# A change to a kernel

A Trainium2 kernel in raw Bass. Each change is traced through the code before it is run; then its result is given, and at the end why.

## The inputs

From the reference program:

~~~python
kernel_name = 'mk_gps_d2_gnn_r16_1dc33a'
~~~

The reference program's inputs, by name, type and shape:

~~~text
x: float32 [3125, 256]
src: int32 [50000]
dst: int32 [50000]
edge_attr_4: float32 [50000, 4]
edge_attr_8: float32 [50000, 8]
node_vec1: float32 [3125, 1]
L0_gnn_W1: float32 [256, 256]
L0_gnn_b1: float32 [256]
L0_gnn_W2: float32 [256, 256]
L0_gnn_b2: float32 [256]
L0_gnn_W_ih: float32 [768, 256]
L0_gnn_b_ih: float32 [768]
L0_gnn_W_hh: float32 [768, 256]
L0_gnn_b_hh: float32 [768]
L0_mix_wq: float32 [256, 256]
L0_mix_bq: float32 [256]
L0_mix_wk: float32 [256, 256]
L0_mix_bk: float32 [256]
L0_mix_wv: float32 [256, 256]
L0_mix_bv: float32 [256]
L0_mix_wo: float32 [256, 256]
L0_mix_bo: float32 [256]
L0_ffn_router_w1: float32 [256, 128]
L0_ffn_router_b1: float32 [128]
L0_ffn_router_w2: float32 [128, 6]
L0_ffn_router_b2: float32 [6]
L0_ffn_expert_w1: float32 [6, 256, 256]
L0_ffn_expert_b1: float32 [6, 256]
L0_ffn_expert_w2: float32 [6, 256, 256]
L0_ffn_expert_b2: float32 [6, 256]
L0_ffn_expert_w3: float32 [6, 256, 256]
L0_ffn_expert_b3: float32 [6, 256]
L1_gnn_W_sc0: float32 [64, 64]
L1_gnn_W_sc1: float32 [64, 64]
L1_gnn_W_lin1_0: float32 [64, 64]
L1_gnn_W_lin1_1: float32 [64, 64]
L1_gnn_fc_w0: float32 [8, 64]
L1_gnn_fc_w1: float32 [64, 256]
L1_gnn_W_lin2_0: float32 [128, 64]
L1_gnn_W_lin2_1: float32 [128, 64]
L1_mix_w_qkv: float32 [256, 1536]
L1_mix_w_out: float32 [512, 256]
L1_mix_b_out: float32 [256]
L1_ffn_router_w: float32 [8, 256]
L1_ffn_w1: float32 [8, 682, 256]
L1_ffn_w2: float32 [8, 256, 682]
L1_ffn_w3: float32 [8, 682, 256]
~~~

## The kernel

This version passes the check below. Parts that the changes do not touch are left out, as marked.

~~~python
from contextlib import ExitStack
import numpy as np
import concourse.bass as bass
from concourse import mybir
F32 = mybir.dt.float32
F32R = mybir.dt.float32r
BF16 = mybir.dt.bfloat16
I16 = mybir.dt.int16
I32 = mybir.dt.int32
U32 = mybir.dt.uint32
ALU = mybir.AluOpType
ACT = mybir.ActivationFunctionType
AX = mybir.AxisListType.X
N, D = 3125, 256
RT, NT = 100, 32
GT, NG = 4, 8
GC = RT * GT
NP = RT * NT
LASTROWS = N - RT * (NT - 1)
KD = D // 128
EC, NCH = 125, 400
UC = 4
NU = NCH // UC
ITC = 2 * UC
NIT = NU // 2
UE = UC * EC
# ... lines 27 to 36 stand in the diff
EXACT = 256
STEPS = 6
EPS = 1e-5
HEADS0, DH0 = 8, 32
HEADS1, DH1 = 8, 64
INNER = HEADS1 * DH1
E0, E1, HID1 = 6, 8, 682
HCH = [(k * 128, min(128, HID1 - k * 128)) for k in range((HID1 + 127) // 128)]
TOP = 2
NBLK = (NP * TOP + E1 * 127) // 128
NBLK += NBLK % 2
MUL = 64
NEG = -1e30
START = 16
def wait_alone(eng, sem, value, passed):
    eng.wait_ge(sem, START + value)
    eng.sem_inc(passed, 1)
def build(nc, A, out, debug=None):
    top = ExitStack()
    names = [0]
    held = []
    def sems(*wanted):
        got = [nc.alloc_semaphore(name=n) for n in wanted]
        engines = (nc.gpsimd, nc.sync, nc.scalar, nc.vector, nc.tensor)
        for n, (sem, name) in enumerate(zip(got, wanted)):
            if "gathered" not in name:
                engines[n % len(engines)].sem_inc(sem, START)
        nc.all_engine_barrier()
        held.extend(got)
        return got
    def phase(f, *args):
        f(nc, *args)
        if held:
            nc.clear_and_free_semaphores(held)
            held.clear()
            nc.all_engine_barrier()
    def sb(ctx, name, shape, dt=F32):
        names[0] += 1
        return ctx.enter_context(nc.sbuf_tensor(f"{name}_{names[0]}", shape, dt))
    with top:
        x_rows = sb(top, "x_rows", [RT, NT, D])
        ident = sb(top, "ident", [128, 128])
        iota_w = sb(top, "iota_w", [EC, W])
        src_t = sb(top, "src_t", [EC, NCH], I32)
        rel0 = sb(top, "rel0", [EC, NCH])
        base_row = sb(top, "base_row", [1, NU], I32)
        rounds_t = sb(top, "rounds_t", [1, 1], I32)
        eps_t = sb(top, "eps_t", [128, 1])
        crowded_t = sb(top, "crowded_t", [1, 1], I32)
        bank = [top.enter_context(nc.psum_tensor(f"bank{k}", [128, 512], F32)) for k in range(8)]
        h_dram = nc.dram_tensor("h_dram", (NP, D), F32).ap()
# ... lines 88 to 95 stand in the diff
              base_dram, span_dram, ea8_dram)
        tables = (src_t, rel0, base_row, rounds_t, iota_w)
        with ExitStack() as ctx:
            nf = sb(ctx, "nf", [128, KD, NP])
            phase(norm_transpose, "n0", sems, sb, x_rows, ident, eps_t, bank, nf, False)
            with ExitStack() as ctx_mix:
# ... lines 102 to 108 stand in the diff
        if debug == "l0a":
            return store_rows(nc, sems, x_rows, out)
        with ExitStack() as ctx:
            xt = sb(ctx, "xt", [128, KD, NP])
            phase(norm_transpose, "n1", sems, sb, x_rows, ident, eps_t, bank, xt, False)
            phase(expert_mlp, A, sems, sb, bank, xt, x_rows)
        if debug == "l0":
            return store_rows(nc, sems, x_rows, out)
        with ExitStack() as ctx:
            xt = sb(ctx, "xt", [128, KD, NP])
            wcomb = sb(ctx, "wcomb", [128, KD, D])
            phase(norm_transpose, "n2", sems, sb, x_rows, ident, eps_t, bank, xt, True)
            phase(galerkin_and_nodes, A, sems, sb, bank, xt, wcomb, h_dram)
            phase(edge_convolution, A, sems, sb, bank, tables, ident, xt, wcomb, x_rows, h_dram, ea8_dram)
        if debug == "l1a":
            return store_rows(nc, sems, x_rows, out)
        with ExitStack() as ctx:
# ... lines 126 to 129 left out
            slot_i = sb(ctx, "slot_i", [RT, NT, TOP], I32)
            expert_i = sb(ctx, "expert_i", [1, NBLK], I32)
            with ExitStack() as ctx_w:
# ... lines 133 to 135 left out
                with ExitStack() as ctx_xt:
                    xt = sb(ctx_xt, "xt", [128, KD, NP])
                    phase(norm_transpose, "n3", sems, sb, x_rows, ident, eps_t, bank, xt, False, (mean_var, rstd),
                          lambda sp: load_experts(sp, A, w13, w2, w_in))
                    phase(route, "r1", A, sems, sb, bank, xt, False, E1, ("rw1",), (), None, picked, weight)
                phase(dispatch, sems, sb, bank, x_rows, mean_var, rstd, picked, slot_i, expert_i, x_slots)
                phase(expert_swiglu, sems, sb, bank, ident, expert_i, x_slots, y_slots, w13, w2, w_in)
            phase(combine, sems, sb, x_rows, slot_i, weight, y_slots)
        store_rows(nc, sems, x_rows, out)
def store_rows(nc, sems, x_rows, out):
    stored, = sems("out_stored")
    with nc.Block() as block:
        @block.sync
        def _(sp):
            sp.dma_start(out[0:RT * (NT - 1), :].rearrange("(t p) d -> p t d", p=RT),
                         x_rows[:, 0:NT - 1, :]).then_inc(stored, 16)
            sp.dma_start(out[RT * (NT - 1):N, :], x_rows[0:LASTROWS, NT - 1, :]).then_inc(stored, 16)
            sp.wait_ge(stored, START + 32)
def setup(nc, A, sems, sb, x_rows, ident, iota_w, src_t, rel0, base_row, rounds_t, eps_t,
          base_dram, span_dram, ea8_dram):
    (x_in, edges_in, ident_zero, ident_done, iota_done, conv, mm_done, mm_stored, bc_loaded,
# ... lines 157 to 160 left out
    with ExitStack() as ctx:
        dst_t = sb(ctx, "dst_t", [EC, NCH], I32)
        dst_f = sb(ctx, "dst_f", [EC, NCH])
        dst_c = sb(ctx, "dst_c", [NU, UE], I32)
        dst_cf = sb(ctx, "dst_cf", [NU, UE])
        lo = sb(ctx, "lo", [NU, 1])
        hi = sb(ctx, "hi", [NU, 1])
# ... lines 168 to 174 left out
        iota_i = sb(ctx, "iota_i", [EC, W], I32)
        ea = sb(ctx, "ea", [128, NCH * EC // EP])
        ea_parts = [sb(ctx, f"ea_part{m}", [128, NCH * EC // EP], F32R) for m in range(PARTS)]
        with nc.Block() as block:
            @block.scalar
            def _(act):
                act.dma_start(ea[:, :], A["ea8"].rearrange("a (p n) -> (a p) n", p=EP)).then_inc(ea_in, 16)
                act.wait_ge(ea_in, START + 16)
                nc.scalar.activation(ea_parts[0][:, :], ea[:, :], ACT.Copy).then_inc(ea_high, 1)
                for at, part, ready in ((0, 0, ea_high), (16, 0, ea_high), (8, 1, ea_low)):
                    act.wait_ge(ready, START + 1)
                    act.dma_start(ea8_dram[at:at + 8, :].rearrange("a (p n) -> (a p) n", p=EP), ea_parts[part][:, :].bitcast(F32))\
                       .then_inc(ea_stored, 16)
                act.wait_ge(ea_stored, START + 48)
            @block.sync
            def _(sp):
                sp.dma_start(dst_t[:, :], A["dst_t"]).then_inc(edges_in, 16)
                sp.dma_start(dst_c[:, :], A["dst_c"]).then_inc(edges_in, 16)
                sp.dma_start(src_t[:, :], A["src_t"]).then_inc(edges_in, 16)
                sp.dma_start(x_rows[:, :, :], A["x_rows"]).then_inc(x_in, 16)
                sp.wait_ge(mm_done, START + 1)
                sp.dma_start(base_dram.rearrange("(p j) -> p j", j=1), lo[:, :]).then_inc(mm_stored, 16)
# ... lines 197 to 203 left out
            def _(pool):
                nc.gpsimd.memset(ident[:, :], 0.0).then_inc(ident_zero, 1)
                nc.gpsimd.iota(iota_i[:, :], pattern=[[1, W]], base=0, channel_multiplier=0).then_inc(iota_done, 1)
                nc.gpsimd.iota(starts_i[:, :], pattern=[[W, MAXROUNDS]], base=0, channel_multiplier=0).then_inc(iota_done, 1)
                pool.wait_ge(ident_zero, START + 1)
                nc.gpsimd.affine_select(out=ident[:, :], in_=ident[:, :], compare_op=ALU.not_equal, fill=1.0,
                                        base=0, pattern=[[-1, 128]], channel_multiplier=1).then_inc(ident_done, 1)
            @block.vector
            def _(dve):
                nc.vector.memset(eps_t[:, :], EPS)
                dve.wait_ge(iota_done, START + 2)
                nc.vector.tensor_copy(iota_w[:, :], iota_i[:, :])
                nc.vector.tensor_copy(starts[:, :], starts_i[:, :]).then_inc(conv, 1)
                dve.wait_ge(edges_in, START + 48)
                nc.vector.tensor_copy(dst_f[:, :], dst_t[:, :]).then_inc(conv, 1)
                nc.vector.tensor_copy(dst_cf[:, :], dst_c[:, :]).then_inc(conv, 1)
# ... lines 220 to 238 left out
def norm_transpose(nc, tag, sems, sb, x_rows, ident, eps_t, bank, xt, by_vector, keep=None, prefetch=None):
# ... lines 240 to 251 left out
                def _(sp):
                    prefetch(sp)
# ... lines 254 to 280 left out
            def _(pe):
                with pe.Fori(0, NG) as g:
                    for j in range(GT):
                        pe.wait_ge(normed[j], START + g + 1)
                        pe.wait_ge(copied[j], START + g)
                        for k in range(KD):
                            ins = nc.tensor.transpose(bank[j][:, k * RT:(k + 1) * RT], xn[:, j, k * 128:(k + 1) * 128],
                                                      ident[0:RT, 0:RT])
                        ins.then_inc(turned[j], 1)
            @block.scalar
            def _(act):
                act.wait_ge(aggr_done, START + 1)
                nc.scalar.activation(std[:, :], mv[:, :, 1], ACT.Sqrt, bias=eps_t[0:RT, :], scale=1.0).then_inc(std_done, 1)
                with act.Fori(0, NG) as g:
                    for j in range(GT):
                        act.wait_ge(turned[j], START + g + 1)
                        nc.scalar.activation(xt[:, :, bass.ds(g * GC + j * RT, RT)],
                                             bank[j][:, 0:KD * RT].rearrange("p (k r) -> p k r", k=KD),
                                             ACT.Copy).then_inc(copied[j], 1)
def linear_attention(nc, A, sems, sb, bank, xt, mix):
# ... lines 301 to 304 left out
    NH = 128 // DH0
    with ExitStack() as ctx:
# ... lines 307 to 319 left out
        ones = sb(ctx, "ones", [RT, 128])
        zeros = sb(ctx, "zeros", [1, 512])
# ... lines 322 to 328 left out
        with nc.Block() as block:
            @block.sync
            def _(sp):
                for t, name in ((wkv, "wkv0"), (wq, "wq0"), (wo, "wo0")):
                    sp.dma_start(t[:, :, :], A[name].rearrange("(k p) n -> p k n", p=128)).then_inc(w_in, 16)
                for t, name in ((bk_bc, "L0_mix_bk"), (bv_bc, "L0_mix_bv")):
                    sp.dma_start(t[:, :], A[name].rearrange("(o n) -> o n", o=1).broadcast_to((RT, D))).then_inc(w_in, 16)
                for t, name in ((bq, "L0_mix_bq_t"), (bo, "L0_mix_bo_t")):
                    sp.dma_start(t[:, :], A[name]).then_inc(w_in, 16)
            @block.gpsimd
            def _(pool):
# ... lines 340 to 345 left out
                nc.gpsimd.affine_select(out=row_bias[:, 1:2], in_=row_bias[:, 1:2], compare_op=ALU.is_ge, fill=NEG,
                                        base=LASTROWS - 1, pattern=[[0, 1]], channel_multiplier=-1).then_inc(mask_done, 1)
# ... lines 348 to 351 left out
            def _(pe):
# ... lines 353 to 355 left out
                with pe.Fori(0, NG) as g:
# ... lines 357 to 363 left out
                    for j in range(GT):
# ... lines 365 to 372 left out
                        ins.then_inc(acc_mm, 1)
                nc.tensor.matmul(acc[:, :], zeros[:, 0:128], zeros[:, :], start=False, stop=True,
                                 skip_group_check=True).then_inc(zero_mm, 1)
                pe.wait_ge(bd_done, START + 1)
                with pe.Fori(0, NG) as g:
                    cols = bass.ds(g * GC, GC)
# ... lines 379 to 399 left out
            def _(dve):
                dve.wait_ge(w_in, START + 16 * 7)
                dve.wait_ge(mask_done, START + 6)
                def keys(g, last):
                    for j in range(GT):
                        n = g * GT + j
                        dve.wait_ge(kv_mm, START + n + 1)
                        dve.wait_ge(acc_mm, START + g * GT)
# ... lines 408 to 423 left out
                for f in range(KD):
                    for h in range(NH):
                        s = slice(h * DH0, (h + 1) * DH0)
# ... lines 427 to 429 left out
                with dve.Fori(0, NG) as g:
# ... lines 431 to 440 left out
                    for f in range(KD):
# ... lines 442 to 448 left out
                        ins = nc.vector.tensor_tensor(o_t[:, f, :], bank[2 + f][:, 0:GC], dn[:, f, :], ALU.mult)
                    ins.then_inc(o_done, 1)
            @block.scalar
            def _(act):
# ... lines 453 to 458 left out
                with act.Fori(0, NG) as g:
                    for f in range(KD):
                        n = g * KD + f
                        act.wait_ge(nd_mm, START + g * KD)
                        act.wait_ge(q_mm, START + n + 1)
                        act.wait_ge(qm_done, START + n + 1)
                        nc.scalar.activation(qr[:, f, :], bank[f][:, 0:GC], ACT.Relu, bias=bq[:, f:f + 1], scale=1.0)\
                          .then_inc(qr_done, 1)
                        nc.scalar.activation(qm[:, f, :], qm[:, f, :], ACT.Exp).then_inc(qe_done, 1)
                    for f in range(KD):
                        n = g * KD + f
# ... lines 470 to 665 stand in the diff
         "w_in bias t1_mm t1 h_mm h high low split w_high w_split nf_high nf_low msg_low a_in a chunk_mm msg "
         "r_mm hn_mm xn_mm z_mm r hn_used t n z blend nf passed").split()))
    NH = KT // HB
    AHEAD = 2
    HH = HN // 2
    with ExitStack() as ctx:
        w1 = sb(ctx, "w1", [128, KD, D])
        w2 = sb(ctx, "w2", [128, KD, D])
        wih = [sb(ctx, f"wih{m}", [128, KD, 3 * D], F32R) for m in range(PARTS)]
# ... lines 675 to 684 left out
        parts = sb(ctx, "parts", [128, PARTS, KT, D], F32R)
        stage = sb(ctx, "stage", [128, HB, D], F32R)
        a_cols = sb(ctx, "a_cols", [128, KT, GC], BF16)
# ... lines 688 to 692 left out
        with nc.Block() as block:
            @block.sync
            def _(sp):
                crowded = sp.value_load(crowded_t[0:1, 0:1], min_val=0, max_val=1)
                with sp.If(crowded < 1):
# ... lines 698 to 701 left out
                    sp.dma_start(b2_bc[:, :], A["L0_gnn_b2"].rearrange("(o n) -> o n", o=1).broadcast_to((128, D)))\
                      .then_inc(w_in, 16)
                    with sp.Fori(0, STEPS) as s:
                        with sp.Fori(0, NG) as g:
                            sp.wait_ge(a_done, START + (s * NG + g) * NH)
                            sp.dma_start(a_cols[:, :, :], a_dram[bass.ds(g, 1), :, :, :].rearrange("o p k c -> (o p) k c"))\
                              .then_inc(a_in, 16)
                    sp.wait_ge(a_done, START + STEPS * NG * NH)
                    sp.dma_start(a_cols[:, :, :], a_dram[0, :, :, :]).then_inc(a_in, 16)
            @block.gpsimd
            def _(pool):
                crowded = pool.value_load(crowded_t[0:1, 0:1], min_val=0, max_val=1)
# ... lines 714 to 726 left out
            def _(pe):
                crowded = pe.value_load(crowded_t[0:1, 0:1], min_val=0, max_val=1)
                with pe.If(crowded < 1):
                    pe.wait_ge(w_in, START + 16 * 8)
                    pe.wait_ge(w_split, START + 2)
                    with pe.Fori(0, STEPS) as s:
# ... lines 733 to 752 left out
                        with pe.Fori(0, NG // 2) as i:
                            for b in range(2):
                                n = s * NG + i * 2 + b
                                pe.wait_ge(msg_low, START + n * KD)
                                for c in range(NH):
                                    wide = a_wide[(b * NH + c) % 2]
                                    pe.wait_ge(split, START + s * NH + c + 1)
# ... lines 760 to 791 left out
            def _(dve):
                crowded = dve.value_load(crowded_t[0:1, 0:1], min_val=0, max_val=1)
                with dve.If(crowded < 1):
# ... lines 795 to 807 left out
                    with dve.Fori(0, STEPS) as s:
# ... lines 809 to 819 left out
                        with dve.Fori(0, NG // 2) as i:
                            for b in range(2):
                                g = i * 2 + b
                                cols = bass.ds(g * GC, GC)
# ... lines 824 to 887 left out
def gated_graph_by_edges(nc, A, sems, sb, bank, tables, nf, h_dram, crowded_t):
    src_t, rel0, base_row, rounds_t, iota_w = tables
# ... lines 890 to 896 left out
    with ExitStack() as ctx:
# ... lines 898 to 908 left out
        base = sb(ctx, "base", [1, NU], I32)
        idx = sb(ctx, "idx", [EC, 2, UC], I32)
        rows = [sb(ctx, f"rows{j}", [EC, D]) for j in range(ITC)]
        hot = sb(ctx, "hot", [EC, 2, UC, W])
# ... lines 913 to 930 left out
        with nc.Block() as block:
# ... lines 932 to 974 left out
            def _(pe):
                crowded = pe.value_load(crowded_t[0:1, 0:1], min_val=0, max_val=1)
                with pe.If(crowded > 0):
# ... lines 978 to 981 left out
                    with pe.Fori(0, STEPS) as s:
                        wait_alone(pe, nf_done, s * NG, passed)
                        with pe.Fori(0, NG) as g:
                            q = s * NG + g
                            cols = bass.ds(g * GC, GC)
# ... lines 987 to 1000 left out
                        with pe.Fori(0, rounds) as r:
                            wait_alone(pe, reset, pe.snap(resets, min_val=0, max_val=STEPS * MAXROUNDS), passed)
                            with pe.Fori(0, NIT) as i:
                                its = count(pe, reg)
                                for b in range(2):
                                    pe.wait_ge(hot_ready[b], START + its + i + 1)
                                    pe.wait_ge(added, START + (its + i) * 2)
                                    for j in range(UC):
                                        pe.wait_ge(gathered[b * UC + j], i * 16 + 16)
                                        for k in range(KD):
                                            ins = nc.tensor.matmul(p_sum[b][:, k * W:(k + 1) * W],
                                                                   rows[b * UC + j][:, k * 128:(k + 1) * 128],
                                                                   hot[:, b, j, :], start=(j == 0 and k == 0), stop=(j == UC - 1),
                                                                   skip_group_check=True)
# ... lines 1015 to 1018 left out
                        with pe.Fori(0, NG) as g:
                            cols = bass.ds(g * GC, GC)
# ... lines 1021 to 1037 left out
            def _(dve):
                crowded = dve.value_load(crowded_t[0:1, 0:1], min_val=0, max_val=1)
                with dve.If(crowded > 0):
# ... lines 1041 to 1045 left out
                    with dve.Fori(0, STEPS) as s:
# ... lines 1047 to 1057 left out
                        with dve.Fori(0, rounds) as r:
                            wait_alone(dve, tab, dve.snap(tabs, min_val=0, max_val=1 << 20), passed)
                            with dve.Fori(0, NIT) as i:
# ... lines 1061 to 1068 left out
                                for b in range(2):
                                    at = dve.value_load(base[0:1, bass.ds(i * 2 + b, 1)], min_val=0, max_val=NP)
# ... lines 1071 to 1134 left out
            def _(act):
                with act.Fori(0, NG) as g:
                    for j in range(GT):
                        t = g * GT + j
                        act.wait_ge(turned, START + t - 1)
                        nc.scalar.activation(s_t[:, j % 2, :, :], a_t[:, :, bass.ds(t * RT, RT)], ACT.Copy).then_inc(staged, 1)
# ... lines 1141 to 1151 left out
            def _(dve):
                with dve.Fori(0, NG) as g:
                    for j in range(GT):
                        dve.wait_ge(turned, START + g * GT + j + 1)
                        row = x_rows[:, bass.ds(g * GT + j, 1), :].rearrange("p a d -> p (a d)")
                        nc.vector.tensor_tensor(row, row, bank[j][0:RT, 0:D], ALU.add).then_inc(added, 1)
def route(nc, tag, A, sems, sb, bank, xt, hidden, count, w_names, b_names, gates=None, picked=None, wt=None):
    (w_in, hid_mm, hid_done, lg_mm, lg_done, step, ex_done, staged, top_done, gate_done) = sems(*(f"{tag}_{s}" for s in (
        "w_in hid_mm hid lg_mm lg step exp staged top gate").split()))
# ... lines 1161 to 1171 left out
        at = sb(ctx, "at", [RT, NT, 8], U32)
        at_f = sb(ctx, "at_f", [RT, NT, 8]) if picked is None else picked
        iota_i = sb(ctx, "iota8i", [RT, 8], I32)
# ... lines 1175 to 1179 left out
            def _(sp):
                sp.wait_ge(step, START + 1)
                sp.dma_start(w1[:, :, :], A[w_names[0]].rearrange("(k p) n -> p k n", p=128)).then_inc(w_in, 16)
                if hidden:
                    sp.dma_start(w2[:, :], A[w_names[1]]).then_inc(w_in, 16)
                    sp.dma_start(b1[:, :], A[b_names[0]].rearrange("(p o) -> p o", o=1)).then_inc(w_in, 16)
                    sp.dma_start(b2[:, 0:count], A[b_names[1]].rearrange("(o n) -> o n", o=1).broadcast_to((RT, count)))\
                      .then_inc(w_in, 16)
            @block.gpsimd
            def _(pool):
                nc.gpsimd.iota(iota_i[:, :], pattern=[[1, 8]], base=0, channel_multiplier=0).then_inc(staged, 1)
# ... lines 1191 to 1229 left out
                def then(ins):
                    n[0] += 1
                    ins.then_inc(step, 1)
                    dve.wait_ge(step, START + n[0])
# ... lines 1234 to 1291 left out
        ones = sb(ctx, "ones", [1, RT])
# ... lines 1293 to 1296 left out
            def _(sp):
                for t, name in zip(w, ("L0_ffn_expert_w1", "L0_ffn_expert_w2", "L0_ffn_expert_w3")):
                    for e in range(E0):
                        sp.dma_start(t[:, e, :, :], A[name][e].rearrange("(k p) n -> p k n", p=128)).then_inc(w_in, 16)
                for t, name in ((b1, "L0_ffn_expert_b1_t"), (b2, "L0_ffn_expert_b2_t")):
                    sp.dma_start(t[:, :, :], A[name]).then_inc(w_in, 16)
                sp.dma_start(b3[:, :, :], A["L0_ffn_expert_b3"].rearrange("(o e) n -> o e n", o=1)).then_inc(w_in, 16)
# ... lines 1304 to 1383 left out
        zeros = sb(ctx, "zeros", [1, 512])
# ... lines 1385 to 1559 left out
    src_t, rel0, base_row, rounds_t, iota_w = tables
# ... lines 1561 to 1573 left out
        base = sb(ctx, "base", [1, NU], I32)
# ... lines 1575 to 1586 left out
        hot = sb(ctx, "hot", [EC, 2, UC, 4, W])
# ... lines 1588 to 1789 left out
                def split(q, b):
                    dve.wait_ge(silu_done, START + q + 1)
                    dve.wait_ge(w_mm, START + q * UC - UC)
                    nc.vector.tensor_copy(hid[:, b, :], hid_raw[:, b, :]).then_inc(hid_high, 1)
                    dve.wait_ge(hid_high, START + q + 1)
                    nc.vector.tensor_tensor(hid[64:, b, :], hid_raw[64:, b, :], hid[64:, b, :], ALU.subtract).then_inc(hid_done, 1)
# ... lines 1796 to 1887 left out
        before = sb(ctx, "before", [RT, RT])
        ones = sb(ctx, "ones", [RT, RT])
# ... lines 1890 to 1893 left out
        ends = [sb(ctx, f"ends{c}", [RT, 8]) for c in range(2)]
# ... lines 1895 to 1925 left out
            def _(pe):
                pe.wait_ge(iota_done, START + 2)
                pe.wait_ge(step, START + 9)
                nc.tensor.matmul(p_before[0:RT, 0:8], before[:, :], sums[1][:, NT - 1, :], start=True, stop=True)
                nc.tensor.matmul(p_all[0:RT, 0:8], ones[:, :], sums[1][:, NT - 1, :], start=True, stop=True).then_inc(mm, 1)
# ... lines 1931 to 1933 left out
                def then(ins):
                    n[0] += 1
                    ins.then_inc(step, 1)
                    dve.wait_ge(step, START + n[0])
# ... lines 1938 to 1986 left out
def expert_swiglu(nc, sems, sb, bank, ident, expert_i, x_slots, y_slots, w13, w2, w_in):
    (x_in_0, x_in_1, xt_mm, xt_done, h1_mm, h3_mm, s_done, g_done, gt_mm, gt_done, y_mm, y_done, y_out_0, y_out_1, passed) = sems(*(
        "e_" + s for s in "x_in_0 x_in_1 xt_mm xt h1_mm h3_mm s g gt_mm gt y_mm y y_out_0 y_out_1 passed".split()))
    x_in, y_out = (x_in_0, x_in_1), (y_out_0, y_out_1)
    NH = len(HCH)
# ... lines 1992 to 2215 left out
def kernel(**inputs):
# ... lines 2217 to 2220 left out
    args = {k[3:]: nc.dram_tensor(k, v.shape, mybir.dt.from_np(v.dtype), kind="ExternalInput").ap()
# ... lines 2222 to 2226 left out
~~~

## The check

Each version is built for the chip and then run in the instruction-level simulator with its race detector on. The run must end, and the outputs must be finite and agree with the reference within bounds. A version can fail by a data race, a semaphore race, a deadlock, NaN or inf, wrong values, a read of memory that it has not written, or a refusal by the build. The simulator fills memory that was never written with NaN and refuses most reads of bytes that still belong to an earlier tile.

## Change 1, to the kernel above

~~~diff
--- before.py
+++ after.py
@@ -27,10 +27,13 @@
 W = 80
 MAXROUNDS = -(-N // W)
 NW_COLS = NP + W
-PC = 2
-NPAIR = NCH // PC
 KT = NP // 128
-KB = 5
+DH, HALVES = 20, 2
+DW = DH * HALVES
+NDT = NP // DW
+TT = NDT // NG // 2
+TC = TT * DW
+RING = 4
 HB = 5
 HN = NP // (KT // HB)
 PARTS = 2
@@ -88,8 +91,8 @@
         base_dram = nc.dram_tensor("base_dram", (NU,), F32).ap()
         span_dram = nc.dram_tensor("span_dram", (NU,), F32).ap()
         a_dram = nc.dram_tensor("a_dram", (NG, 128, KT, GC), BF16).ap()
-        pair_dram = [nc.dram_tensor(f"pair_{e}_dram", (NPAIR,), F32).ap() for e in ("lo", "hi")]
-        range_dram = nc.dram_tensor("range_dram", (NT, 2), I32).ap()
+        chunk_dram = [nc.dram_tensor(f"chunk_{e}_dram", (NCH,), F32).ap() for e in ("lo", "hi")]
+        range_dram = nc.dram_tensor("range_dram", (NDT, 2), I32).ap()
         ea8_dram = nc.dram_tensor("ea8_dram", (3 * 8, NCH * EC), F32).ap()
         x_slots, y_slots = (nc.dram_tensor(f"{e}_slots", (NBLK * 128, D), F32).ap() for e in "xy")
         phase(setup, A, sems, sb, x_rows, ident, iota_w, src_t, rel0, base_row, rounds_t, eps_t,
@@ -102,7 +105,7 @@
                 mix = sb(ctx_mix, "mix", [128, KD, NP])
                 phase(linear_attention, A, sems, sb, bank, nf, mix)
                 phase(add_transposed, "mix", sems, bank, sb, ident, x_rows, mix)
-            phase(adjacency, A, sems, sb, bank, src_t, a_dram, pair_dram, range_dram, crowded_t, x_slots)
+            phase(adjacency, A, sems, sb, bank, src_t, a_dram, chunk_dram, range_dram, crowded_t, x_slots)
             phase(gated_graph, A, sems, sb, bank, nf, a_dram, crowded_t)
             phase(gated_graph_by_edges, A, sems, sb, bank, tables, nf, h_dram, crowded_t)
             phase(add_transposed, "gnn", sems, bank, sb, ident, x_rows, nf)
@@ -470,196 +473,205 @@
                         act.wait_ge(out_mm, START + n + 1)
                         nc.scalar.activation(mix[:, f, bass.ds(g * GC, GC)], bank[(4, 7)[f]][:, 0:GC], ACT.Identity,
                                              bias=bo[:, f:f + 1], scale=1.0).then_inc(mix_done, 1)
-def adjacency(nc, A, sems, sb, bank, src_t, a_dram, pair_dram, range_dram, crowded_t, x_slots):
-    (edges_in, iota_done, step, pairs_out, pairs_in, range_out, range_in, tile_iota, zeros, hot_0, hot_1, used_0, used_1,
-     acc_mm, cols_done, squared, stored, bad_mm, slots_out, passed) = sems(*("a_" + s for s in (
-         "edges_in iota step pairs_out pairs_in range_out range_in tile_iota zeros hot_0 hot_1 used_0 used_1 "
-         "acc_mm cols squared stored bad_mm slots_out passed").split()))
-    hot_done, used = (hot_0, hot_1), (used_0, used_1)
-    BANKS = ((3, 4, 0, 1, 2), (3, 4, 5, 6, 7))
-    NBANK = len(BANKS[0])
-    ORDER = (2, 3, 4, 0, 1)
+def adjacency(nc, A, sems, sb, bank, src_t, a_dram, chunk_dram, range_dram, crowded_t, x_slots):
+    (edges_in, iota_done, step, ends_done, chunks_out, chunks_in, tiles_done, range_out, range_in, zeros, table_done, hot_done, used,
+     acc_mm, cols_done, stored, bad_done, bad_mm, slots_out, passed) = sems(*("a_" + s for s in (
+         "edges_in iota step ends chunks_out chunks_in tiles range_out range_in zeros table hot used "
+         "acc_mm cols stored bad bad_mm slots_out passed").split()))
     with ExitStack() as ctx:
-        dst_t = sb(ctx, "dst_t", [EC, NCH], I32)
-        dst_f = sb(ctx, "dst_f", [EC, NCH])
-        src_f = sb(ctx, "src_f", [EC, NCH])
-        dst_p = sb(ctx, "dst_p", [NU, NPAIR // NU, PC * EC], I32)
-        dst_pf = sb(ctx, "dst_pf", [NU, NPAIR // NU, PC * EC])
-        ends = sb(ctx, "ends", [NU, 2, NPAIR // NU])
-        ends_bc = sb(ctx, "ends_bc", [NT, 2, NPAIR])
-        up_i = sb(ctx, "up_i", [NT, NPAIR], I32)
-        up = sb(ctx, "up", [NT, NPAIR])
-        down = sb(ctx, "down", [NT, NPAIR])
-        tile_i = sb(ctx, "tile_i", [NT, 2], I32)
-        tile_at = sb(ctx, "tile_at", [NT, 2])
-        meets = sb(ctx, "meets", [NT, NPAIR])
-        first = sb(ctx, "first", [NT, 1])
-        last = sb(ctx, "last", [NT, 1])
-        range_i = sb(ctx, "range_i", [NT, 2], I32)
-        ranges = sb(ctx, "ranges", [1, NT, 2], I32)
-        iota_i = sb(ctx, "iota_i", [EC, RT], I32)
-        iota_t = sb(ctx, "iota_t", [EC, RT])
-        iota_s = sb(ctx, "iota_s", [EC, NP], I16)
-        hot_dst = sb(ctx, "hot_dst", [EC, PC, RT], BF16)
-        hot_src = [sb(ctx, f"hot_src{c}", [EC, NP], BF16) for c in range(PC)]
-        nil = sb(ctx, "nil", [1, KB * RT], BF16)
-        squares = sb(ctx, "squares", [128, KT, RT], BF16)
-        a_cols = sb(ctx, "a_cols", [128, KT, GC], BF16)
-        square_sum = sb(ctx, "square_sum", [128, NT])
-        bad = sb(ctx, "bad", [128, NT])
-        bad_row = sb(ctx, "bad_row", [128, 1])
+        iota_at = sb(ctx, "iota_at", [EC, HALVES * KT * DH], I16)
+        tile_at = sb(ctx, "tile_at", [EC, NDT])
+        edge_at = sb(ctx, "edge_at", [EC, NCH])
+        hot_lo = sb(ctx, "hot_lo", [EC, NCH, 128], BF16)
+        ranges = sb(ctx, "ranges", [1, NDT, 2], I32)
+        nil = sb(ctx, "nil", [1, KT * DH], BF16)
         ones = sb(ctx, "ones", [128, 1])
         no_rows = sb(ctx, "no_rows", [128, D])
-        p_bad = bank[0]
+        with ExitStack() as ctx_tab:
+            iota_i = sb(ctx_tab, "iota_i", [EC, 128], I32)
+            iota_lo = sb(ctx_tab, "iota_lo", [EC, 128], BF16)
+            src_lo_i = sb(ctx_tab, "src_lo_i", [EC, NCH], I32)
+            src_lo = sb(ctx_tab, "src_lo", [EC, NCH], BF16)
+            src_hi_i = sb(ctx_tab, "src_hi_i", [EC, NCH], I32)
+            src_hi = sb(ctx_tab, "src_hi", [EC, NCH])
+            dst_t = sb(ctx_tab, "dst_t", [EC, NCH], I32)
+            dst_f = sb(ctx_tab, "dst_f", [EC, NCH])
+            dst_p = sb(ctx_tab, "dst_p", [NU, UC, EC], I32)
+            dst_pf = sb(ctx_tab, "dst_pf", [NU, UC, EC])
+            ends = sb(ctx_tab, "ends", [NU, 2, UC])
+            ends_bc = sb(ctx_tab, "ends_bc", [NDT, 2, NCH])
+            up_i = sb(ctx_tab, "up_i", [NDT, NCH], I32)
+            up = sb(ctx_tab, "up", [NDT, NCH])
+            down = sb(ctx_tab, "down", [NDT, NCH])
+            meets = sb(ctx_tab, "meets", [NDT, NCH])
+            bounds_i = sb(ctx_tab, "bounds_i", [NDT, 2], I32)
+            bounds = sb(ctx_tab, "bounds", [NDT, 2])
+            tile_i = sb(ctx_tab, "tile_i", [EC, NDT], I32)
+            first = sb(ctx_tab, "first", [NDT, 1])
+            last = sb(ctx_tab, "last", [NDT, 1])
+            range_i = sb(ctx_tab, "range_i", [NDT, 2], I32)
+            with nc.Block() as block:
+                @block.sync
+                def _(sp):
+                    sp.dma_start(dst_p[:, :, :], A["dst_c"].rearrange("u (c e) -> u c e", e=EC)).then_inc(edges_in, 16)
+                    sp.dma_start(dst_t[:, :], A["dst_t"]).then_inc(edges_in, 16)
+                    sp.wait_ge(ends_done, START + 2)
+                    for k in range(2):
+                        sp.dma_start(chunk_dram[k].rearrange("(u c) -> u c", u=NU), ends[:, k, :]).then_inc(chunks_out, 16)
+                    sp.wait_ge(chunks_out, START + 32)
+                    for k in range(2):
+                        sp.dma_start(ends_bc[:, k, :], chunk_dram[k].rearrange("(o c) -> o c", o=1).broadcast_to((NDT, NCH)))\
+                          .then_inc(chunks_in, 16)
+                    sp.wait_ge(tiles_done, START + 2)
+                    sp.dma_start(range_dram, range_i[:, :]).then_inc(range_out, 16)
+                    sp.wait_ge(range_out, START + 16)
+                    sp.dma_start(ranges[:, :, :], range_dram.rearrange("(o t) k -> o t k", o=1)).then_inc(range_in, 16)
+                    sp.wait_ge(range_in, START + 16)
+                @block.gpsimd
+                def _(pool):
+                    nc.gpsimd.iota(iota_i[:, :], pattern=[[1, 128]], base=0, channel_multiplier=0)
+                    nc.gpsimd.iota(up_i[:, :], pattern=[[1, NCH]], base=1, channel_multiplier=0)
+                    nc.gpsimd.iota(bounds_i[:, :], pattern=[[DW, 2]], base=0, channel_multiplier=DW)
+                    nc.gpsimd.iota(tile_i[:, :], pattern=[[-DW * KT, NDT]], base=0, channel_multiplier=0)
+                    nc.gpsimd.iota(iota_at[:, :].rearrange("p (h k c) -> p h k c", h=HALVES, k=KT),
+                                   pattern=[[DH * KT, HALVES], [1, KT], [KT, DH]], base=0, channel_multiplier=0).then_inc(iota_done, 1)
+                    nc.gpsimd.memset(nil[:, :], 0.0)
+                    nc.gpsimd.memset(ones[:, :], 1.0)
+                    nc.gpsimd.memset(no_rows[:, :], 0.0).then_inc(zeros, 1)
+                @block.vector
+                def _(dve):
+                    n = [0]
+                    def then(ins):
+                        ins.then_inc(step, 1)
+                        n[0] += 1
+                        dve.wait_ge(step, START + n[0])
+                    nc.vector.tensor_scalar(src_lo_i[:, :], src_t[:, :], 127, None, ALU.bitwise_and)
+                    then(nc.vector.tensor_scalar(src_hi_i[:, :], src_t[:, :], 7, None, ALU.arith_shift_right))
+                    nc.vector.tensor_copy(src_lo[:, :], src_lo_i[:, :])
+                    nc.vector.tensor_copy(src_hi[:, :], src_hi_i[:, :])
+                    dve.wait_ge(edges_in, START + 32)
+                    nc.vector.tensor_copy(dst_f[:, :], dst_t[:, :])
+                    then(nc.vector.tensor_copy(dst_pf[:, :, :], dst_p[:, :, :]))
+                    nc.vector.tensor_reduce(ends[:, 0, :], dst_pf[:, :, :], AX, ALU.min).then_inc(ends_done, 1)
+                    nc.vector.tensor_reduce(ends[:, 1, :], dst_pf[:, :, :], AX, ALU.max).then_inc(ends_done, 1)
+                    dve.wait_ge(iota_done, START + 1)
+                    nc.vector.tensor_copy(iota_lo[:, :], iota_i[:, :])
+                    nc.vector.tensor_copy(tile_at[:, :], tile_i[:, :])
+                    nc.vector.tensor_copy(bounds[:, :], bounds_i[:, :])
+                    nc.vector.scalar_tensor_tensor(out=edge_at[:, :], in0=dst_f[:, :], scalar=float(KT), in1=src_hi[:, :],
+                                                   op0=ALU.mult, op1=ALU.add)
+                    then(nc.vector.tensor_copy(up[:, :], up_i[:, :]))
+                    def table(part):
+                        cut = slice(part * (NCH // 5), (part + 1) * (NCH // 5))
+                        nc.vector.tensor_tensor(
+                            hot_lo[:, cut, :],
+                            iota_lo[:, :].rearrange("p (o w) -> p o w", o=1).broadcast_to((EC, NCH // 5, 128)),
+                            src_lo[:, cut].rearrange("p (c o) -> p c o", o=1).broadcast_to((EC, NCH // 5, 128)),
+                            ALU.is_equal).then_inc(table_done, 1)
+                    table(0)
+                    dve.wait_ge(chunks_in, START + 32)
+                    then(nc.vector.tensor_scalar(down[:, :], up[:, :], -1.0, float(NCH + 1), ALU.mult, ALU.add))
+                    then(nc.vector.tensor_scalar(meets[:, :], ends_bc[:, 0, :], bounds[:, 1:2], None, ALU.is_lt))
+                    then(nc.vector.scalar_tensor_tensor(out=meets[:, :], in0=ends_bc[:, 1, :], scalar=bounds[:, 0:1],
+                                                        in1=meets[:, :], op0=ALU.is_ge, op1=ALU.mult))
+                    nc.vector.tensor_tensor(up[:, :], up[:, :], meets[:, :], ALU.mult)
+                    then(nc.vector.tensor_tensor(down[:, :], down[:, :], meets[:, :], ALU.mult))
+                    nc.vector.tensor_reduce(last[:, :], up[:, :], AX, ALU.max)
+                    then(nc.vector.tensor_reduce(first[:, :], down[:, :], AX, ALU.max))
+                    then(nc.vector.tensor_scalar(first[:, :], first[:, :], -1.0, float(NCH), ALU.mult, ALU.add))
+                    then(nc.vector.tensor_scalar(first[:, :], first[:, :], float(NCH - 1), None, ALU.min))
+                    then(nc.vector.scalar_tensor_tensor(out=last[:, :], in0=first[:, :], scalar=1.0, in1=last[:, :],
+                                                        op0=ALU.add, op1=ALU.max))
+                    nc.vector.tensor_copy(range_i[:, 0:1], first[:, :]).then_inc(tiles_done, 1)
+                    nc.vector.tensor_copy(range_i[:, 1:2], last[:, :]).then_inc(tiles_done, 1)
+                    for part in range(1, 5):
+                        table(part)
+        hot_at = sb(ctx, "hot_at", [EC, RING, HALVES * KT * DH], BF16)
+        a_cols = [sb(ctx, f"a_cols{b}", [128, KT, TC], BF16) for b in range(2)]
+        edge_sum = sb(ctx, "edge_sum", [128, NDT * HALVES])
+        bad = sb(ctx, "bad", [128, NDT * HALVES])
+        bad_row = sb(ctx, "bad_row", [128, 1])
+        p_bad = bank[7]
         def tile_range(eng, t):
             return [eng.value_load(ranges[0:1, bass.ds(t, 1), k:k + 1].rearrange("p a b -> p (a b)"), min_val=k,
-                                   max_val=NPAIR - 1 + k) for k in range(2)]
-        def cols(j, i):
-            return (a_cols[:, i * KB:(i + 1) * KB, j * RT:(j + 1) * RT],
-                    bank[BANKS[j % 2][i]][:, 0:KB * RT].rearrange("p (k r) -> p k r", k=KB))
+                                   max_val=NCH - 1 + k) for k in range(2)]
         with nc.Block() as block:
             @block.sync
             def _(sp):
-                sp.dma_start(dst_p[:, :, :], A["dst_c"].rearrange("u (q e) -> u q e", e=PC * EC)).then_inc(edges_in, 16)
-                sp.dma_start(dst_t[:, :], A["dst_t"]).then_inc(edges_in, 16)
-                sp.wait_ge(step, START + 3)
-                for k in range(2):
-                    sp.dma_start(pair_dram[k].rearrange("(u q) -> u q", u=NU), ends[:, k, :]).then_inc(pairs_out, 16)
-                sp.wait_ge(pairs_out, START + 32)
-                for k in range(2):
-                    sp.dma_start(ends_bc[:, k, :], pair_dram[k].rearrange("(o c) -> o c", o=1).broadcast_to((NT, NPAIR)))\
-                      .then_inc(pairs_in, 16)
-                sp.wait_ge(step, START + 13)
-                sp.dma_start(range_dram, range_i[:, :]).then_inc(range_out, 16)
-                sp.wait_ge(range_out, START + 16)
-                sp.dma_start(ranges[:, :, :], range_dram.rearrange("(o t) k -> o t k", o=1)).then_inc(range_in, 16)
-                sp.wait_ge(zeros, START + 1)
                 sp.dma_start(x_slots.rearrange("(b p) d -> p b d", p=128),
                              no_rows[:, :].rearrange("p (o d) -> p o d", o=1).broadcast_to((128, NBLK, D))).then_inc(slots_out, 16)
                 with sp.Fori(0, NG) as g:
-                    sp.wait_ge(cols_done, START + (g * GT + GT) * NBANK)
-                    sp.dma_start(a_dram[bass.ds(g, 1), :, :, :].rearrange("o p k c -> (o p) k c"), a_cols[:, :, :])\
-                      .then_inc(stored, 16)
-                sp.wait_ge(stored, START + NG * 16)
+                    for b in range(2):
+                        sp.wait_ge(cols_done, START + (g * 2 * TT + b * TT + TT) * HALVES)
+                        sp.dma_start(a_dram[bass.ds(g, 1), :, :, b * TC:(b + 1) * TC].rearrange("o p k c -> (o p) k c"),
+                                     a_cols[b][:, :, :]).then_inc(stored, 16)
+                sp.wait_ge(stored, START + NG * 2 * 16)
                 sp.wait_ge(slots_out, START + 16)
-            @block.gpsimd
-            def _(pool):
-                nc.gpsimd.iota(up_i[:, :], pattern=[[1, NPAIR]], base=1, channel_multiplier=0)
-                nc.gpsimd.iota(tile_i[:, :], pattern=[[RT, 2]], base=0, channel_multiplier=RT)
-                nc.gpsimd.iota(iota_i[:, :], pattern=[[1, RT]], base=0, channel_multiplier=0)
-                nc.gpsimd.iota(iota_s[:, :], pattern=[[1, NP]], base=0, channel_multiplier=0).then_inc(iota_done, 1)
-                nc.gpsimd.memset(nil[:, :], 0.0)
-                nc.gpsimd.memset(ones[:, :], 1.0)
-                nc.gpsimd.memset(no_rows[:, :], 0.0).then_inc(zeros, 1)
             @block.vector
             def _(dve):
-                n = [0]
-                def then(ins):
-                    ins.then_inc(step, 1)
-                    n[0] += 1
-                    dve.wait_ge(step, START + n[0])
-                dve.wait_ge(edges_in, START + 32)
-                dve.wait_ge(iota_done, START + 1)
-                nc.vector.tensor_copy(dst_f[:, :], dst_t[:, :])
-                nc.vector.tensor_copy(src_f[:, :], src_t[:, :])
-                nc.vector.tensor_copy(iota_t[:, :], iota_i[:, :]).then_inc(tile_iota, 1)
-                nc.vector.tensor_copy(up[:, :], up_i[:, :])
-                nc.vector.tensor_copy(tile_at[:, :], tile_i[:, :])
-                then(nc.vector.tensor_copy(dst_pf[:, :, :], dst_p[:, :, :]))
-                then(nc.vector.tensor_reduce(ends[:, 0, :], dst_pf[:, :, :], AX, ALU.min))
-                then(nc.vector.tensor_reduce(ends[:, 1, :], dst_pf[:, :, :], AX, ALU.max))
-                dve.wait_ge(pairs_in, START + 32)
-                then(nc.vector.tensor_scalar(down[:, :], up[:, :], -1.0, float(NPAIR + 1), ALU.mult, ALU.add))
-                then(nc.vector.tensor_scalar(meets[:, :], ends_bc[:, 0, :], tile_at[:, 1:2], None, ALU.is_lt))
-                then(nc.vector.scalar_tensor_tensor(out=meets[:, :], in0=ends_bc[:, 1, :], scalar=tile_at[:, 0:1],
-                                                    in1=meets[:, :], op0=ALU.is_ge, op1=ALU.mult))
-                nc.vector.tensor_tensor(up[:, :], up[:, :], meets[:, :], ALU.mult)
-                then(nc.vector.tensor_tensor(down[:, :], down[:, :], meets[:, :], ALU.mult))
-                nc.vector.tensor_reduce(last[:, :], up[:, :], AX, ALU.max)
-                then(nc.vector.tensor_reduce(first[:, :], down[:, :], AX, ALU.max))
-                then(nc.vector.tensor_scalar(first[:, :], first[:, :], -1.0, float(NPAIR), ALU.mult, ALU.add))
-                then(nc.vector.tensor_scalar(first[:, :], first[:, :], float(NPAIR - 1), None, ALU.min))
-                then(nc.vector.scalar_tensor_tensor(out=last[:, :], in0=first[:, :], scalar=1.0, in1=last[:, :],
-                                                    op0=ALU.add, op1=ALU.max))
-                then(nc.vector.tensor_copy(range_i[:, 0:1], first[:, :]))
-                then(nc.vector.tensor_copy(range_i[:, 1:2], last[:, :]))
-                dve.wait_ge(range_in, START + 16)
-                dve.wait_ge(zeros, START + 1)
                 visits = dve.alloc_register("a_visits_dve")
                 dve.reg_mov(visits, 0)
                 with dve.Fori(0, NG) as g:
-                    for j in range(GT):
-                        t = g * GT + j
+                    for j in range(2 * TT):
+                        t = g * (2 * TT) + j
                         lo, hi = tile_range(dve, t)
-                        wait_alone(dve, tile_iota, t + 1, passed)
                         with dve.Fori(lo, hi) as u:
-                            v = dve.snap(visits, min_val=0, max_val=NT * NPAIR)
-                            for c in range(PC):
-                                col = bass.ds(u * PC + c, 1)
-                                dve.wait_ge(used[c], START + v)
-                                nc.vector.tensor_scalar(hot_dst[:, c, :], iota_t[:, :], dst_f[:, col], None, ALU.is_equal)
-                                nc.vector.tensor_scalar(hot_src[c][:, :], iota_s[:, :], src_f[:, col], None, ALU.is_equal)\
-                                  .then_inc(hot_done[c], 1)
+                            v = dve.snap(visits, min_val=0, max_val=NDT * NCH)
+                            dve.wait_ge(used, START + v - (RING - 1))
+                            nc.vector.tensor_scalar(hot_at[:, bass.ds(v & (RING - 1), 1), :].rearrange("p o c -> p (o c)"),
+                                                    iota_at[:, :], edge_at[:, bass.ds(u, 1)], tile_at[:, bass.ds(t, 1)],
+                                                    ALU.subtract, ALU.is_equal).then_inc(hot_done, 1)
                             dve.reg_add(visits, visits, 1)
-                        nc.vector.tensor_scalar(iota_t[:, :], iota_t[:, :], float(RT), None, ALU.add).then_inc(tile_iota, 1)
-                dve.wait_ge(squared, START + NT)
-                then(nc.vector.tensor_scalar(bad[:, :], square_sum[:, :], float(EXACT * EXACT), None, ALU.is_ge))
-                then(nc.vector.tensor_reduce(bad_row[:, :], bad[:, :], AX, ALU.max))
+                dve.wait_ge(cols_done, START + NDT * HALVES)
+                nc.vector.tensor_scalar(bad[:, :], edge_sum[:, :], float(EXACT), None, ALU.is_ge).then_inc(bad_done, 1)
+                dve.wait_ge(bad_done, START + 1)
+                nc.vector.tensor_reduce(bad_row[:, :], bad[:, :], AX, ALU.max).then_inc(bad_done, 1)
                 dve.wait_ge(bad_mm, START + 1)
-                then(nc.vector.tensor_scalar(bad[0:1, 0:1], p_bad[0:1, 0:1], 0.5, None, ALU.is_ge))
-                then(nc.vector.tensor_copy(crowded_t[:, :], bad[0:1, 0:1]))
+                nc.vector.tensor_scalar(bad[0:1, 0:1], p_bad[0:1, 0:1], 0.5, None, ALU.is_ge).then_inc(bad_done, 1)
+                dve.wait_ge(bad_done, START + 3)
+                nc.vector.tensor_copy(crowded_t[:, :], bad[0:1, 0:1])
             @block.tensor
             def _(pe):
-                pe.wait_ge(range_in, START + 16)
                 pe.wait_ge(zeros, START + 1)
                 visits = pe.alloc_register("a_visits_pe")
                 pe.reg_mov(visits, 0)
                 def counts(t, j):
                     lo, hi = tile_range(pe, t)
-                    banks = BANKS[j % 2]
-                    pe.wait_ge(cols_done, START + (t - 1) * NBANK)
-                    for i in ORDER:
-                        if i < 2:
-                            pe.wait_ge(cols_done, START + (t - 1) * NBANK + i + 1)
-                        nc.tensor.matmul(bank[banks[i]][:, 0:KB * RT], nil[:, 0:128], nil[:, :], start=True, stop=False,
-                                         skip_group_check=True)
+                    to = [bank[(j % 2) * HALVES + h][:, 0:KT * DH] for h in range(HALVES)]
+                    pe.wait_ge(cols_done, START + (t - 1) * HALVES)
+                    for h in range(HALVES):
+                        nc.tensor.matmul(to[h], nil[:, 0:128], nil[:, :], start=True, stop=False, skip_group_check=True)
                     with pe.Fori(lo, hi) as u:
-                        v = pe.snap(visits, min_val=0, max_val=NT * NPAIR)
-                        for c in range(PC):
-                            pe.wait_ge(hot_done[c], START + v + 1)
-                            for i in ORDER:
-                                for k in range(KB):
-                                    at = (i * KB + k) * 128
-                                    ins = nc.tensor.matmul(bank[banks[i]][:, k * RT:(k + 1) * RT], hot_src[c][:, at:at + 128],
-                                                           hot_dst[:, c, :], start=False, stop=False, skip_group_check=True)
-                            ins.then_inc(used[c], 1)
+                        v = pe.snap(visits, min_val=0, max_val=NDT * NCH)
+                        pe.wait_ge(hot_done, START + v + 1)
+                        for h in range(HALVES):
+                            hot = hot_at[:, bass.ds(v & (RING - 1), 1), h * KT * DH:(h + 1) * KT * DH].rearrange("p o c -> p (o c)")
+                            ins = nc.tensor.matmul(to[h], hot_lo[:, bass.ds(u, 1), :].rearrange("p o c -> p (o c)"), hot,
+                                                   start=False, stop=False, skip_group_check=True)
+                        ins.then_inc(used, 1)
                         pe.reg_add(visits, visits, 1)
-                    for i in ORDER:
-                        ins = nc.tensor.matmul(bank[banks[i]][:, 0:1], nil[:, 0:128], nil[:, 0:1], start=False, stop=True,
+                    for h in range(HALVES):
+                        ins = nc.tensor.matmul(to[h][:, 0:2], nil[:, 0:128], nil[:, 0:2], start=False, stop=True,
                                                skip_group_check=True)
                     ins.then_inc(acc_mm, 1)
                 with pe.Fori(0, NG) as g:
-                    for j in range(GT):
-                        counts(g * GT + j, j)
-                pe.wait_ge(cols_done, START + NT * NBANK)
-                pe.wait_ge(step, START + 15)
+                    for j in range(2 * TT):
+                        counts(g * (2 * TT) + j, j)
+                pe.wait_ge(bad_done, START + 2)
                 nc.tensor.matmul(p_bad[0:1, 0:1], bad_row[:, :], ones[:, :], start=True, stop=True).then_inc(bad_mm, 1)
             @block.scalar
             def _(act):
-                act.wait_ge(zeros, START + 1)
                 with act.Fori(0, NG) as g:
-                    for j in range(GT):
-                        t = g * GT + j
+                    for j in range(2 * TT):
+                        t = g * (2 * TT) + j
+                        b, at = j // TT, (j % TT) * DW
                         act.wait_ge(acc_mm, START + t + 1)
-                        act.wait_ge(stored, START + g * 16)
-                        act.wait_ge(squared, START + t - GT + 1)
-                        for i in range(NBANK):
-                            to, read = cols(j, i)
-                            nc.scalar.activation(to, read, ACT.Copy).then_inc(cols_done, 1)
-                        act.wait_ge(cols_done, START + (t + 1) * NBANK)
-                        act.wait_ge(squared, START + t)
-                        nc.scalar.activation(squares[:, :, :], a_cols[:, :, j * RT:(j + 1) * RT], ACT.Square,
-                                             accum_out=square_sum[:, bass.ds(t, 1)]).then_inc(squared, 1)
+                        if j % TT == 0:
+                            act.wait_ge(stored, START + (g * 2 + b - 1) * 16)
+                        for h in range(HALVES):
+                            nc.scalar.activation(a_cols[b][:, :, at + h * DH:at + (h + 1) * DH],
+                                                 bank[(j % 2) * HALVES + h][:, 0:KT * DH].rearrange("p (k c) -> p k c", k=KT),
+                                                 ACT.Copy, accum_out=edge_sum[:, bass.ds(t * HALVES + h, 1)]).then_inc(cols_done, 1)
 def gated_graph(nc, A, sems, sb, bank, nf, a_dram, crowded_t):
     (w_in, bias_done, t1_mm, t1_done, h_mm, h_done, high, low, split, w_high, w_split, nf_high, nf_low, msg_low, a_in, a_done, chunk_mm, msg_done,
      r_mm, hn_mm, xn_mm, z_mm, r_done, hn_used, t_done, n_done, z_done, blend, nf_done, passed) = sems(*("d_" + s for s in (
~~~

### Trace

1. The diff, in order.
- Constants: `PC`, `NPAIR`, `KB` go. New: DH=20, HALVES=2, DW=40, NDT=3200/40=80, TT=5, TC=200, RING=4. KT=25, NCH=400.
- DRAM: `chunk_dram` 2×(400,), `range_dram` (80,2). The phase call is renamed to match.
- `adjacency`: 20 semaphores. One block builds `hot_lo`, `edge_at`, `tile_at`, `iota_at` and `ranges`. A second counts into banks 0..3 through the ring `hot_at`, copies into `a_cols[0..1]`, stores halves to `a_dram`, and tests `edge_sum` through bank 7.

2. Names. The tuple and the string both hold 20 entries in the same order. Other uses of `KB`, `PC` or `NPAIR` in left-out lines cannot be seen.

3. Space per partition. Top level: x_rows 32768, ident 512, iota_w 320, src_t and rel0 3200, base_row 400, small ones; nf 25600. About 62.8 KB. Lasting in adjacency: hot_lo 400·128·2=102400, iota_at 2000, edge_at 1600, tile_at 320, ranges 640, nil 1000, no_rows 1024. About 109 KB. Second block: hot_at 8000, a_cols 20000, edge_sum and bad 1280. About 29.3 KB, more than the tables' 24 KB. The sum is about 201,000 bytes, against about 212,800 usable. It fits with over 11 KB left.

4. First block, inputs. `src_lo_i` and `src_hi_i` are followed by a `then` wait before the copies. `src_lo`, `src_hi` and `dst_f` precede `then(dst_pf)`. `edge_at` therefore reads finished `dst_f` and `src_hi`. `iota_lo` is covered by `then(... up ...)` before `table(0)`. The iotas carry one increment on the last. Each Q7 core finishes its share of one instruction before the next, so completion of the last covers the earlier ones.

5. Ranges. `bounds_i` gives 40p and 40p+40. Tile 0: chunks with min<40 and max>=0. `first` = 400−max(400−c), `last` = max(c+1). Tile 79 holds dst 3160 and up, beyond 3125: first=400 is clipped to 399, last=400, one visit with zeros. `value_load` bounds 0..399 and 1..400 hold. SP waits `ends_done` START+2, `chunks_out` START+32, `tiles_done` START+2 and `range_out` START+16. Each is the total of its increments. The left-out host code decides whether `dst_c` splits into the same chunks as `dst_t`.

6. Does the one-hot hit the right column? `iota_at` = 500h + k + 25c. The instruction computes `iota_at - edge_at == tile_at`, that is 500h+k+25c = 25(dst−40t)+src_hi. Example: t=1, dst=63, src_hi=3 gives 578 = 500+3·25+3, so h=1, c=3, k=3, which is dst 40+20+3. Values stay under 80000, exact in fp32, and 999 fits I16. The output partition is src&127, and the layout k·20+c matches the `(k c)` view. Values are right.

7. Tables freed, then `hot_at` and others take their bytes. All DMAs of the first block are awaited in full. `table_done` has no waiter, but the tables are read in the next `nc.Block()`. What a block end guarantees is relied on here.

8. Ring. DVE waits `used` START+v−3: v=0 needs 13, v=3 needs 16, v=4 needs 17, meaning visit 0 is read, and slot 0 is rewritten. v=400 needs visit 396 read, same slot. PE waits `hot_done` START+v+1. The increment sits on the h=1 matmul, and the Trainium skill's TensorE page has matmuls complete in program order. The slots are safe. How the builder bounds `v & (RING - 1)` is not shown.

9. PSUM. Tile t uses banks (j%2)·2+h; ten tiles per g keep parity. PE waits `cols_done` START+(t−1)·2: t=0 needs 14, t=2 needs 18, so tile 0 is evacuated. t=79 needs 172, tiles 0..77. ACT waits `acc_mm` START+t+1, after both halves' last matmul. 500 columns fit a bank. `start=True` on nil clears and zeroes all 500 columns. No collision: the parities differ.

10. The crowded test. `cols_done` START+160 covers every `edge_sum` column. Increments 1, 2 and 3 of `bad_done` each come before their waits. PE waits START+2, and `bad_mm` precedes the bank 7 read. A sum below 256 of nonnegative counts keeps each exact in bf16. `accum_out` is fp32.

11. Stores. Number them n=2g+b. SP waits only
`sp.wait_ge(cols_done, START + (g * 2 * TT + b * TT + TT) * HALVES)`, then issues store n from `a_cols[b]` with `.then_inc(stored, 16)`. ACT before buffer b waits
`act.wait_ge(stored, START + (g * 2 + b - 1) * 16)`.
n=0: 0; n=1: 16; both pass at once. n=2: 32, meaning store 0, which reads `a_cols[0]`. n=3: 48, meaning stores 0 and 1. n=15: 16+14·16=240, stores 0..13.
As a count in whole stores this is exactly enough. But can other increments meet it?

12. At n=2, stores 0 and 1 have both been issued: store 1 needs `cols_done` START+20, and ACT reached that with no wait on store 0, since n=1 needed only START+0. SP has no wait on `stored` between the two. Both DMAs can be in flight on one semaphore. Value 32 may be 15 from store 0 plus 1 from store 1. The DMA page says the increments come from up to 16 engines that finish independently, that completion is not FIFO per issuing engine, and that two in-flight DMAs sharing a semaphore let such a wait pass early; it asks for one semaphore per in-flight slot. Does another line order store 0 before store 1? `cols_done` comes from ACT, and no line adds a wait. The same holds for every n≥2. The removed code had a single `a_cols` and waited for every issued store (`START + g * 16`), so there only one store could be in flight.

13. Consequence of step 12: ACT may overwrite `a_cols[0]` while store 0 still reads it. The cause is a wait met by mixed increments; the memory overlap follows from it. On timings where a store of 1.28 MB ends long before five more tiles do, values stay right, so only a detector that examines the semaphore would report. Elsewhere the kernel has `x_in_0 x_in_1`, `y_out_0 y_out_1` and `gathered[...]` per slot, in keeping with that discipline.

14. The remainder. The `x_slots` store has its own semaphore and is awaited in full. The final `stored` START+256 is the total of 16 stores. Waits and increments form no cycle.

15. Weighing. Arithmetic, ring, banks and space hold. The one open fault is `stored`, shared by two double-buffered stores and awaited at a partial count. It is present from n=2 on every schedule as an unordered pair of increments. The forecast is a semaphore race at ACT's wait on `stored`.

Verdict before the run: it fails with a semaphore race (chance of passing: 22 in 100).

### Result

The version failed with a semaphore race.

~~~text
SemaphoreRace: Activation (I-11271) waits for semaphore $115 a_stored >= 32, which can be met by SP (I-1214) (incremented it to 32) and also by SP (I-1226) (incremented it to 48): on hardware the wait may pass after either.
~~~

## Trying a fix

Steps 11 and 12 found this: Activation's wait on `a_stored` for 32 is n=2 (START + 16), and the SP increments to 32 and 48 are stores 0 and 1, unordered. Each `a_cols` buffer needs its own semaphore, with one store in flight.

~~~diff
--- before.py
+++ after.py
@@ -476,7 +476,8 @@
 def adjacency(nc, A, sems, sb, bank, src_t, a_dram, chunk_dram, range_dram, crowded_t, x_slots):
     (edges_in, iota_done, step, ends_done, chunks_out, chunks_in, tiles_done, range_out, range_in, zeros, table_done, hot_done, used,
-     acc_mm, cols_done, stored, bad_done, bad_mm, slots_out, passed) = sems(*("a_" + s for s in (
+     acc_mm, cols_done, stored_0, stored_1, bad_done, bad_mm, slots_out, passed) = sems(*("a_" + s for s in (
          "edges_in iota step ends chunks_out chunks_in tiles range_out range_in zeros table hot used "
-         "acc_mm cols stored bad bad_mm slots_out passed").split()))
+         "acc_mm cols stored_0 stored_1 bad bad_mm slots_out passed").split()))
+    stored = (stored_0, stored_1)
     with ExitStack() as ctx:
         iota_at = sb(ctx, "iota_at", [EC, HALVES * KT * DH], I16)
@@ -605,6 +606,7 @@
                         sp.wait_ge(cols_done, START + (g * 2 * TT + b * TT + TT) * HALVES)
                         sp.dma_start(a_dram[bass.ds(g, 1), :, :, b * TC:(b + 1) * TC].rearrange("o p k c -> (o p) k c"),
-                                     a_cols[b][:, :, :]).then_inc(stored, 16)
-                sp.wait_ge(stored, START + NG * 2 * 16)
+                                     a_cols[b][:, :, :]).then_inc(stored[b], 16)
+                for b in range(2):
+                    sp.wait_ge(stored[b], START + NG * 16)
                 sp.wait_ge(slots_out, START + 16)
             @block.vector
@@ -668,5 +670,5 @@
                         act.wait_ge(acc_mm, START + t + 1)
                         if j % TT == 0:
-                            act.wait_ge(stored, START + (g * 2 + b - 1) * 16)
+                            act.wait_ge(stored[b], START + g * 16)
                         for h in range(HALVES):
                             nc.scalar.activation(a_cols[b][:, :, at + h * DH:at + (h + 1) * DH],
~~~

Before refilling buffer b in round g, ACT now waits for all g earlier stores of that buffer. The next store on `stored[b]` is issued only after `cols_done` from that refill, so it is ordered after the wait. Both final waits ask for START + 128, the total of eight stores each. The phase holds 21 semaphores instead of 20. The remaining risk is a fault in the unseen lines or later phases that this race hid. Chance of passing: 88 in 100.

The patched version passed the check.

The pass confirms that a semaphore per buffer removes the race, with the ring, banks and ranges of change 1 kept; the patched version was not run on a chip. The patch cures the fault. It gives up no overlap, since the store of one buffer may still run while ACT fills the other, and costs one more semaphore.

## Why change 1 failed

An increment that a wait did not count is safe when it is ordered after the wait or after the increments counted. Store 1's increments were ordered after neither. The message applies this rule, and the Trainium skill's DMA page asks for one semaphore per in-flight slot. Before the change, the single `a_cols` with the wait `START + g * 16` kept each store behind the previous one's completion.

The trace in hindsight. The forecast was right. Steps 11 and 12 decided it and hold: the first counts the waits, the second finds that nothing orders store 1 after store 0. The pass of the patched version settles, for the simulator, the doubts over space (step 3), table bytes reused after the first block (step 7) and the `v & (RING - 1)` index (step 8), since the patch leaves them alone. It also bears out, for the inputs of the check, the layout of `dst_c` that step 5 left to host code not printed. Step 7 leaned on what a block end guarantees, and the run shows no more than that the check accepts it here.

To carry over. When one staging buffer becomes two, check whether the second buffer's DMA can be issued before the first one's completion is awaited; if so, on a shared semaphore a wait meant for the first DMA alone can be met in part by the second's increments. Give each buffer its own semaphore, or issue the second DMA only after a wait that the first one's full count must meet.
